# A change to a kernel

A Trainium2 kernel in Tile for eight cores. Each change is traced through the code before it is run; then its result is given, and at the end why.

## The inputs

From the reference program:

~~~python
kernel_name = 'mk_seq_postln_d1_jaxref_r4_3f31a7'
_drawn_inputs = setup_float32
def setup_float32(seed: int=0):
    np.random.seed(seed)
    _w = jnp.asarray
    def _L0_attn_setup():
        import math
        import jax, jax.numpy as jnp
        import numpy as np
        NUM_HEADS = 32
        HIDDEN = 1024
        HEAD_DIM = HIDDEN // NUM_HEADS
        NEG_INF = -1e+30
        def _alibi_slopes(n: int) -> jnp.ndarray:
            cp2 = 2 ** math.floor(math.log2(n))
            base = 2.0 ** (-2.0 ** (-(math.log2(cp2) - 3)))
            slopes = base ** np.arange(1, cp2 + 1, dtype=np.float64)
            if cp2 != n:
                extra_base = 2.0 ** (-2.0 ** (-(math.log2(2 * cp2) - 3)))
                rem = min(cp2, n - cp2)
                extra = extra_base ** np.arange(1, 1 + 2 * rem, 2, dtype=np.float64)
                slopes = np.concatenate([slopes, extra])
            return jnp.asarray(slopes, dtype=jnp.float32)
        key = jax.random.key(0)
        k1, k2, k3 = jax.random.split(key, 3)
        B, S = (2, 512)
        hidden_states = jax.random.normal(k1, (B, S, HIDDEN), dtype=jnp.float32)
        Wqkv = jax.random.normal(k2, (HIDDEN, NUM_HEADS * HEAD_DIM + 2 * HEAD_DIM), dtype=jnp.float32) * 0.02
        Wo = jax.random.normal(k3, (HIDDEN, HIDDEN), dtype=jnp.float32) * 0.02
        return {'hidden_states': hidden_states, 'Wqkv': Wqkv, 'Wo': Wo}
    _L0_attn_in = _L0_attn_setup()
    def _L0_ffn_setup():
        import jax, jax.numpy as jnp
        import numpy as np
        GROUP_SIZE = 128
        QMAX = 7.0
        QMIN = -8.0
        def quantize_dequantize(w):
            out_f, in_f = w.shape
            wg = w.reshape(out_f, in_f // GROUP_SIZE, GROUP_SIZE)
            absmax = jnp.max(jnp.abs(wg), axis=-1, keepdims=True)
            scale = absmax / QMAX
            safe_scale = jnp.where(scale > 0, scale, 1.0)
            q = jnp.clip(jnp.round(wg / safe_scale), QMIN, QMAX)
            wq = q * scale
            return wq.reshape(out_f, in_f)
        key = jax.random.key(0)
        k1, k2, k3 = jax.random.split(key, 3)
        B, S, D_IN, D_OUT = (4, 512, 1024, 1024)
        x = jax.random.normal(k1, (B, S, D_IN), dtype=jnp.float32)
        weight = jax.random.normal(k2, (D_OUT, D_IN), dtype=jnp.float32) * 0.02
        bias = jax.random.normal(k3, (D_OUT,), dtype=jnp.float32) * 0.02
        return {'x': x, 'weight': weight, 'bias': bias}
    _L0_ffn_in = _L0_ffn_setup()
    _d = {'L0_attn_hidden_states': _L0_attn_in['hidden_states'], 'L0_attn_Wqkv': _L0_attn_in['Wqkv'], 'L0_attn_Wo': _L0_attn_in['Wo'], 'L0_ffn_weight': _L0_ffn_in['weight'], 'L0_ffn_bias': _L0_ffn_in['bias']}
    _x0 = _d['L0_attn_hidden_states']
    _d['L0_attn_hidden_states'] = jax.random.normal(jax.random.fold_in(jax.random.key(0), 1), (4, 1024, 1024), dtype=_x0.dtype)
    del _x0
    return _d
def setup_float32(seed=0):
    import zlib
    import numpy as np
    out = dict(_drawn_inputs(seed))
    spreads = {}
    factors = {'L0_ffn_bias': 3.407}
    for name, (base, spread) in spreads.items():
        noise = np.random.default_rng([zlib.crc32(name.encode()), seed]).standard_normal(out[name].shape)
        drawn = base * np.exp(spread * noise) if base else spread * noise
        out[name] = jnp.asarray(drawn.astype(out[name].dtype))
    for name, factor in factors.items():
        out[name] = (out[name] * factor).astype(out[name].dtype)
    return out
def setup_inputs():
    return {k: jnp.asarray(v).astype(jnp.bfloat16) for k, v in setup_float32(0).items()}
~~~

## The kernel

This version passes the check below.

~~~python
import math
import ml_dtypes
import numpy as np
import concourse.bass as bass
from concourse import mybir
from concourse.libnrt import PhysicalAddress, get_dma_mask_from_physical, logical_to_physical_core_id
AF = mybir.ActivationFunctionType
ALU = mybir.AluOpType
AX = mybir.AxisListType
ET = mybir.EngineType
BF = mybir.dt.bfloat16
F32 = mybir.dt.float32
I32 = mybir.dt.int32
H = 1024
NHEAD = 32
D = 32
EPS = 1e-5
MAGIC = 12582912.0
NAUG = 3
def input_shard_spec():
    return {
        "L0_attn_hidden_states": (("core_a", "core_b"), None, None),
        "L0_ffn_weight": (("core_a", "core_b", "hbm"), None),
    }
def _slopes():
    base = 2.0 ** (-(2.0 ** (-(math.log2(NHEAD) - 3))))
    return base ** np.arange(1, NHEAD + 1, dtype=np.float64)
def _split(v, n):
    out, rem = [], np.asarray(v, np.float64)
    for _ in range(n):
        p = rem.astype(np.float32).astype(ml_dtypes.bfloat16)
        out.append(p)
        rem = rem - p.astype(np.float64)
    return out
def _tables():
    bf = ml_dtypes.bfloat16
    p = np.arange(128)
    i = np.arange(64)
    par_tab = np.zeros((2, 128, 256), bf)
    for par in range(2):
        own = (p[:64, None] <= i[None, :])
        oth = (p[:64, None] <= i[None, :]) if par == 1 else (p[:64, None] < i[None, :])
        m = np.concatenate([own, oth], 0).astype(np.float32)
        par_tab[par, :, 0:128] = np.concatenate([m, m], 1).astype(bf)
        kloc = np.concatenate([2 * p[:64], 2 * p[:64] + 1 - 2 * par]).astype(np.float32)
        for r in range(4):
            par_tab[par, 32 * r, 128:256] = kloc.astype(bf)
            par_tab[par, 32 * r + 1, 128:256] = kloc.astype(bf)
            par_tab[par, 32 * r + 2:32 * r + 5, 128:256] = bf(1.0)
    s = _slopes()
    t = np.arange(512)
    am = np.zeros((4, 5, NAUG, 512), bf)
    for h in range(4 * NAUG):
        g, r = divmod(h, 4)
        c = max(0.0, 127.0 * s[h] - 60.0)
        hi, lo = _split(np.full(512, s[h]), 2)
        am[r, 0, g], am[r, 1, g] = hi, lo
        shi = hi.astype(np.float64) + lo.astype(np.float64)
        v = _split(-2.0 * shi * t - c, 3)
        for k in range(3):
            am[r, 2 + k, g] = v[k]
    sel = np.zeros((8, 128, 8), np.float32)
    for r in range(8):
        sel[r, :, r] = 1.0
    eh = np.zeros((2, 128, 8, NHEAD - 4 * NAUG), np.float32)
    for par in range(2):
        kloc = np.concatenate([2 * p[:64] + par, 2 * p[:64] + 1 - par])
        k = kloc[:, None] + 128 * np.arange(8)[None, :]
        eh[par] = np.exp(s[None, None, 4 * NAUG:] * (k[:, :, None] - 512.0))
    return eh.reshape(2, 128, -1), par_tab, am.reshape(4, 5, NAUG * 512), np.eye(128, dtype=np.float32).astype(bf), sel
def kernel(tc, ins, outs):
    nc = tc.nc
    x = ins["L0_attn_hidden_states"]
    wqkv = ins["L0_attn_Wqkv"]
    wo = ins["L0_attn_Wo"]
    wf = ins["L0_ffn_weight"]
    bf_ = ins["L0_ffn_bias"]
    out = outs[0]
    eh_np, par_np, am_np, id_np, sel_np = _tables()
    par_d = nc.inline_tensor(par_np, name="partab")
    am_d = nc.inline_tensor(am_np, name="alitab")
    eh_d = nc.inline_tensor(eh_np, name="ehtab")
    id_d = nc.inline_tensor(id_np, name="identab")
    sel_d = nc.inline_tensor(sel_np, name="seltab")
    SC = D ** -0.5
    pid = nc.sync.partition_id()
    par = pid & 1
    with (
        tc.sbuf_pool(name="wts", bufs=1) as wp,
        tc.sbuf_pool(name="work", bufs=2) as wk,
        tc.psum_pool(name="ps_s", bufs=3) as pss,
        tc.psum_pool(name="ps_g", bufs=2) as psg,
    ):
        xo = [wp.tile([128, H], BF, name=f"xo{j}") for j in range(4)]
        xv = x[0].rearrange("(c two) h -> c two h", two=2)
        wkv = wp.tile([128, 8, 64], BF, name="wkv")
        wq = wp.tile([128, 8, H], BF, name="wq")
        wos = wp.tile([128, 8, H], BF, name="wos")
        ident = wp.tile([128, 128], BF, name="ident")
        ptab = wp.tile([128, 256], BF, name="ptab")
        am = wp.tile([128, NAUG, 512], BF, name="am")
        eh = wp.tile([128, 8, NHEAD - 4 * NAUG], F32, name="eh")
        vh = wp.tile([128, 8, NHEAD - 4 * NAUG, 33], BF, name="vh")
        sel = wp.tile([128, 8], F32, name="sel")
        wsh = wk.tile([128, 8, 128], BF, name="wsh", tag="rq")
        bb = wp.tile([128, H], BF, name="bb")
        wqv = wqkv[:, :].rearrange("(t p) n -> p t n", p=128)
        nc.scalar.dma_start(out=ident[:], in_=id_d[:, :])
        for j in range(4):
            nc.sync.dma_start(out=xo[j][:], in_=xv[128 * j:128 * j + 128, bass.ds(par, 1), :])
            if j == 0:
                nc.sync.dma_start(out=wkv[:], in_=wqv[:, :, H:H + 64])
        nc.sync.dma_start(out=wq[:, :, 0:256], in_=wqv[:, :, 0:256])
        nc.sync.dma_start(out=ptab[:], in_=par_d[bass.ds(par, 1), :, :])
        for r in range(4):
            nc.scalar.dma_start(out=am[32 * r:32 * r + 5, :, :], in_=am_d[r])
        nc.sync.dma_start(out=eh[:], in_=eh_d[bass.ds(par, 1), :, :])
        nc.sync.dma_start(out=sel[:], in_=sel_d[bass.ds(pid, 1), :, :])
        ones = wp.tile([128, 1], BF, name="ones")
        nc.vector.memset(ones[:], 1.0)
        dum = wp.tile([128, 1], F32, name="dum")
        nc.vector.memset(dum[:], 1.0)
        nc.scalar.activation(dum[:], dum[:], AF.Exp)
        def rsqrt(y, v):
            yi, t = y.bitcast(I32), wk.tile([128, 2], F32, name="nwt")
            nc.vector.tensor_single_scalar(yi, v.bitcast(I32), 1, op=ALU.logical_shift_right)
            nc.vector.tensor_scalar(out=yi, in0=yi, scalar1=-1.0, scalar2=float(0x5F3759DF), op0=ALU.mult, op1=ALU.add)
            for _ in range(3):
                nc.vector.scalar_tensor_tensor(out=t[:, 0:1], in0=y, scalar=v, in1=y, op0=ALU.mult, op1=ALU.mult)
                nc.vector.tensor_scalar(out=t[:, 1:2], in0=t[:, 0:1], scalar1=-0.5, scalar2=1.5, op0=ALU.mult, op1=ALU.add)
                nc.vector.tensor_tensor(out=y, in0=y, in1=t[:, 1:2], op=ALU.mult)
        vv = wp.tile([128, 8, 32], BF, name="vv")
        krv = wk.tile([128, 8, 64], BF, name="krv", tag="rT")
        wall = wp.tile([128, 8, 8, 128], BF, name="wall")
        every = [wp.tile([128, 8, H], BF, name=f"every{j}") for j in range(4)]
        fin = xo
        xT = wp.tile([128, 8, 512], BF, name="xT")
        kt = wp.tile([128, 8, 128], BF, name="kt")
        va = wp.tile([128, 8, 33], BF, name="va")
        qt = [wp.tile([128, 512], BF, name=f"qt{g}") for g in range(8)]
        NP = 3
        pt = [wp.tile([128, 4, H], BF, name=f"pt{i}") for i in range(NP)]
        for i in range(NP):
            nc.gpsimd.memset(pt[i][:, :, 0:64], 0.0)
        nc.gpsimd.memset(va[:, :, 32:33], 1.0)
        with tc.collective(replica_groups=[list(range(8))], shared_outs=[krv[:], vv[:], wall[:]] + [e[:] for e in every], sems=14) as cc, tc.manual_schedule(engines={ET.PE}):
            k_sem, w_sem, v_sem = cc.sems[0], cc.sems[1], cc.sems[6]
            wk4 = wk.tile([128, 8, 4, 32], BF, name="wk4", tag="aT")
            nc.vector.tensor_copy(wk4[:], wkv[:, :, None, 0:32].broadcast_to([128, 8, 4, 32]))
            kvp = pss.tile([128, 2, 512], F32, name="kvp", tag="s")
            vps = kvp[0:64, 1, 0:256].rearrange("p (a b) -> p a b", a=8)
            def kvproj(j):
                for t in range(8):
                    nc.tensor.matmul(kvp[:, 0, 128 * j:128 * j + 128], wk4[:, t, :, :].rearrange("p a b -> p (a b)"), xT[:, t, 128 * j:128 * j + 128], start=(j == 0 and t == 0), stop=(t == 7), skip_group_check=True)
                for kb in (2 * j, 2 * j + 1):
                    for t in range(8):
                        nc.tensor.matmul(vps[:, kb, :], xT[:, t, 64 * kb:64 * kb + 64], wkv[:, t, 32:64], start=(kb == 0 and t == 0), stop=(t == 7), skip_group_check=True)
            for j in range(4):
                tp = psg.tile([128, 8, 128], BF, name="tp", tag="gen")
                for t in range(8):
                    nc.tensor.transpose(tp[:, t, :], xo[j][:, 128 * t:128 * t + 128], ident[:])
                eng = nc.vector.tensor_copy if j % 2 == 0 else nc.scalar.copy
                eng(xT[:, :, 128 * j:128 * j + 128], tp[:])
                if j > 0:
                    kvproj(j - 1)
            kvproj(3)
            kto = wk.tile([128, 8, 64], BF, name="kto", tag="rT")
            nc.vector.tensor_scalar(out=kto[:], in0=kvp[:, 0, :].rearrange("p (a b) -> p a b", a=8), scalar1=SC, scalar2=None, op0=ALU.mult)
            nc.scalar.copy(vv[0:64], vps)
            nc.vector.tensor_copy(kt[:, :, 0:64], kto[:])
            for arm in tc.SwitchCoreId([ET.Pool], n=128):
                dst = PhysicalAddress.from_phys(logical_to_physical_core_id(arm.logical ^ 1))
                mask = get_dma_mask_from_physical(arm.pa.phys, dst.phys)
                n = bin(get_dma_mask_from_physical(dst.phys, arm.pa.phys)).count("1")
                cc.remote_dma(krv[:], kto[:], remote_sem=k_sem, pid=dst.pnc, routing_id=dst.rid, dma_engine_mask=mask)
                cc.remote_dma(vv[64:128], vv[0:64], remote_sem=v_sem, pid=dst.pnc, routing_id=dst.rid, dma_engine_mask=mask)
                cc.wait_inc(k_sem, n, acquire=[krv[:]])
                cc.wait_inc(v_sem, n, acquire=[vv[64:128]])
            nc.vector.tensor_copy(kt[:, :, 64:128], krv[:])
            nc.gpsimd.tensor_copy(va[:, :, 0:32], vv[:])
            for h0 in range(256, 1024, 256):
                nc.vector.tensor_copy(wq[:, 0:1, h0:h0 + 1], krv[:, 0:1, 0:1])
                nc.sync.dma_start(out=wq[:, :, h0:h0 + 256], in_=wqv[:, :, h0:h0 + 256])
            nc.vector.tensor_copy(wsh[:, 0:1, 0:1], krv[:, 0:1, 0:1])
            nc.sync.dma_start(out=wsh[:], in_=wf[:, :].rearrange("p (g i) -> p g i", g=8))
            nc.vector.tensor_copy(wos[:, 0:1, 0:1], krv[:, 0:1, 0:1])
            nc.sync.dma_start(out=wos[:], in_=wo[:, :].rearrange("(t p) n -> p t n", p=128))
            nc.sync.dma_start(out=bb[:], in_=bf_[None, :].broadcast_to([128, H]))
            def qproj(g):
                st = {}
                def piece(hh):
                    if hh == 0:
                        st["qp"] = psg.tile([128, 512], F32, name="qp", tag="gen")
                    for t in range(4 * hh, 4 * hh + 4):
                        nc.tensor.matmul(st["qp"][:], wq[:, t, 128 * g:128 * g + 128], xT[:, t, :], start=(t == 0), stop=(t == 7))
                    if hh == 1:
                        nc.vector.tensor_copy(qt[g][:], st["qp"][:])
                return [lambda: piece(0), lambda: piece(1)]
            for f in qproj(0) + qproj(1):
                f()
            for g in range(NAUG, 8):
                h0 = 4 * (g - NAUG)
                nc.gpsimd.tensor_tensor(out=vh[:, :, h0:h0 + 4, :], in0=va[:, :, None, :].broadcast_to([128, 8, 4, 33]), in1=eh[:, :, h0:h0 + 4, None].broadcast_to([128, 8, 4, 33]), op=ALU.mult)
            def wprep():
                amx = wk.tile([128, 8], F32, name="amx", bufs=1)
                nc.vector.tensor_reduce(out=amx[:], in_=wsh[:], axis=AX.X, op=ALU.max, apply_absolute_value=True)
                scl = wk.tile([128, 8], F32, name="scl", bufs=1)
                nc.vector.tensor_scalar(out=scl[:], in0=amx[:], scalar1=1.0 / 7.0, scalar2=None, op0=ALU.mult)
                saf = wk.tile([128, 8], F32, name="saf", bufs=1)
                nc.vector.tensor_scalar(out=saf[:], in0=scl[:], scalar1=0.0, scalar2=None, op0=ALU.is_le)
                nc.vector.tensor_tensor(out=saf[:], in0=saf[:], in1=scl[:], op=ALU.add)
                nc.vector.reciprocal(saf[:], saf[:])
                wf32 = wk.tile([128, 8, 128], F32, name="wf32", tag="u")
                nc.gpsimd.tensor_tensor(out=wf32[:], in0=wsh[:], in1=saf[:, :, None].broadcast_to([128, 8, 128]), op=ALU.mult)
                nc.vector.tensor_scalar(out=wf32[:], in0=wf32[:], scalar1=MAGIC, scalar2=MAGIC, op0=ALU.add, op1=ALU.subtract)
                nc.vector.tensor_scalar(out=wf32[:], in0=wf32[:], scalar1=7.0, scalar2=-8.0, op0=ALU.min, op1=ALU.max)
                nc.gpsimd.tensor_tensor(out=wf32[:], in0=wf32[:], in1=scl[:, :, None].broadcast_to([128, 8, 128]), op=ALU.mult)
                ws = wk.tile([128, 1], F32, name="ws", bufs=1)
                nc.vector.tensor_reduce(out=ws[:], in_=wf32[:], axis=AX.XY, op=ALU.add)
                nc.vector.tensor_scalar(out=ws[:], in0=ws[:], scalar1=-1.0 / H, scalar2=-1.0 / H, op0=ALU.mult, op1=ALU.add)
                idw = wk.tile([128, 8, 128], F32, name="idw", tag="u")
                nc.gpsimd.tensor_tensor(out=idw[:], in0=ident[:, None, :].broadcast_to([128, 8, 128]), in1=sel[:, :, None].broadcast_to([128, 8, 128]), op=ALU.mult)
                wc = wk.tile([128, 8, 128], BF, name="wc", tag="aT")
                nc.vector.scalar_tensor_tensor(out=wc[:], in0=wf32[:], scalar=ws[:, 0:1], in1=idw[:], op0=ALU.add, op1=ALU.add)
                wtp = psg.tile([128, 8, 128], BF, name="wtp", tag="gen")
                for t in range(8):
                    nc.tensor.transpose(wtp[:, t, :], wc[:, t, :], ident[:])
                wT = wk.tile([128, H], BF, name="wT", tag="rT")
                nc.vector.tensor_copy(wT[:], wtp[:].rearrange("p a b -> p (a b)"))
                inc = cc.remote_dma_broadcast_einops(wall[:].rearrange("p r i o -> p r (i o)"), wT[:], remote_sem=w_sem, repeat="R p f -> S p R f")
                cc.wait_inc(w_sem, inc, acquire=[wall[:]])
            npt = [0]
            def attention(j, g, at):
                P = pt[npt[0] % NP]
                npt[0] += 1
                blocks = [(2 * j + 1, 64, 64)] + [(kb, 0, 128) for kb in range(2 * j, -1, -1)]
                units, cur, width = [], [], 0
                for b in blocks:
                    if width + b[2] > 512:
                        units.append(cur)
                        cur, width = [], 0
                    cur.append(b)
                    width += b[2]
                units.append(cur)
                def scores(u, col):
                    n = sum(b[2] for b in u)
                    sp = [pss.tile([128, 2, 512], F32, name="sp", tag="s") for _ in range(2)]
                    o = 0
                    for bi, (kb, c0, w) in enumerate(u):
                        c = 128 * j + c0
                        for r in range(4):
                            nc.tensor.matmul(sp[r // 2][:, r % 2, o:o + w], kt[32 * r:32 * r + 32, kb, :], qt[g][32 * r:32 * r + 32, c:c + w], start=(bi == 0), stop=(g >= NAUG), skip_group_check=True)
                        if g < NAUG:
                            for r in range(4):
                                nc.tensor.matmul(sp[r // 2][:, r % 2, o:o + w], ptab[32 * r:32 * r + 5, 128:256], am[32 * r:32 * r + 5, g, c - 64 * kb:c - 64 * kb + w], start=False, stop=True, skip_group_check=True)
                        o += w
                    for a in range(2):
                        nc.scalar.activation(P[:, 2 * a:2 * a + 2, col:col + n], sp[a][:, :, 0:n], AF.Exp)
                    if col == 64:
                        nc.vector.tensor_tensor(out=P[:, :, 64:192], in0=P[:, :, 64:192], in1=ptab[:, None, 0:128].broadcast_to([128, 4, 128]), op=ALU.mult)
                def pvs():
                    pv = psg.tile([128, 4, 33], F32, name="pv", tag="gen")
                    nb = len(blocks)
                    for r in range(4):
                        for bi, (kb, c0, w) in enumerate(blocks):
                            mv = va[:, kb, :] if g < NAUG else vh[:, kb, 4 * (g - NAUG) + r, :]
                            nc.tensor.matmul(pv[:, r, :], P[:, r, 128 * bi:128 * bi + 128], mv, start=(r == 0 and bi == 0), stop=(bi == nb - 1), skip_group_check=True)
                    rc = wk.tile([128, 4, 1], F32, name="rc", bufs=3)
                    nc.vector.reciprocal(rc[:], pv[:, :, 32:33])
                    nc.vector.tensor_tensor(out=at[:, g, :].rearrange("p (r d) -> p r d", r=4), in0=pv[:, :, 0:32], in1=rc[:].broadcast_to([128, 4, 32]), op=ALU.mult)
                steps, col = [], 64
                for u in units:
                    steps.append(lambda u=u, col=col: scores(u, col))
                    col += sum(b[2] for b in u)
                return steps, pvs
            def post(j, at):
                st = {}
                def tr():
                    tp = psg.tile([128, 8, 128], BF, name="atp", tag="gen")
                    for t in range(8):
                        nc.tensor.transpose(tp[:, t, :], at[:, t, :], ident[:])
                    st["aT"] = wk.tile([128, 8, 128], BF, name="aT")
                    nc.vector.tensor_copy(st["aT"][:], tp[:])
                    st["rT"] = wk.tile([128, 8, 128], BF, name="rT")
                    st["rq"] = wk.tile([128, 8, 128], BF, name="rq")
                def wo_q(q):
                    if q % 2 == 0:
                        st["rp"] = psg.tile([128, 4, 128], F32, name="rp", tag="gen")
                    hh, rp = q // 2, st["rp"]
                    for b in range(2 * (q % 2), 2 * (q % 2) + 2):
                        ho = 4 * hh + b
                        for t in range(8):
                            nc.tensor.matmul(rp[:, b, :], wos[:, t, 128 * ho:128 * ho + 128], st["aT"][:, t, :], start=(t == 0), stop=(t == 7), skip_group_check=True)
                    if q % 2 == 1:
                        sl = slice(4 * hh, 4 * hh + 4)
                        nc.vector.tensor_tensor(out=st["rT"][:, sl, :], in0=rp[:], in1=xT[:, sl, 128 * j:128 * j + 128], op=ALU.add)
                        nc.gpsimd.tensor_tensor(out=st["rq"][:, sl, :], in0=st["rT"][:, sl, :], in1=st["rT"][:, sl, :], op=ALU.mult)
                def stats():
                    sp_ = psg.tile([128, 2], F32, name="stp", tag="gen")
                    for k, src in enumerate((st["rT"], st["rq"])):
                        for t in range(8):
                            nc.tensor.matmul(sp_[:, k:k + 1], src[:, t, :], ones[:], start=(k == 0 and t == 0), stop=(t == 7), skip_group_check=True)
                    mv = wk.tile([128, 2], F32, name="mv")
                    nc.vector.tensor_scalar(out=mv[:], in0=sp_[:], scalar1=1.0 / H, scalar2=None, op0=ALU.mult)
                    v = wk.tile([128, 4], F32, name="vv")
                    nc.vector.tensor_tensor(out=v[:, 0:1], in0=mv[:, 0:1], in1=mv[:, 0:1], op=ALU.mult)
                    nc.vector.scalar_tensor_tensor(out=v[:, 1:2], in0=mv[:, 1:2], scalar=EPS, in1=v[:, 0:1], op0=ALU.add, op1=ALU.subtract)
                    rstd = wk.tile([128, 1], F32, name="rstd")
                    rsqrt(rstd[:], v[:, 1:2])
                    nc.vector.tensor_tensor(out=v[:, 2:3], in0=v[:, 1:2], in1=rstd[:], op=ALU.mult)
                    nc.vector.tensor_scalar(out=v[:, 3:4], in0=v[:, 1:2], scalar1=EPS, scalar2=None, op0=ALU.mult)
                    st["v"] = v
                    st["u"] = wk.tile([128, 2, 512], F32, name="u")
                    st["bs"] = wk.tile([128, 2, 6], F32, name="bs")
                def ffn_q(q):
                    hh = q // 2
                    if q % 2 == 0:
                        st["up"] = psg.tile([128, 512], F32, name="up", tag="gen")
                    up = st["up"]
                    for t in range(4 * (q % 2), 4 * (q % 2) + 4):
                        nc.tensor.matmul(up[:], st["rT"][:, t, :], wall[:, 4 * hh:4 * hh + 4, t, :], start=(t == 0), stop=(t == 7))
                    if q % 2 == 1:
                        nc.vector.scalar_tensor_tensor(out=st["u"][:, hh, :], in0=bb[:, 512 * hh:512 * hh + 512], scalar=st["v"][:, 2:3], in1=up[:], op0=ALU.mult, op1=ALU.add)
                        nc.vector.bn_stats(st["bs"][:, hh, :], st["u"][:, hh, :])
                def ln():
                    ag = wk.tile([128, 2], F32, name="ag")
                    nc.vector.bn_aggr(ag[:], st["bs"][:].rearrange("p a b -> p (a b)"))
                    w = wk.tile([128, 3], F32, name="w3")
                    nc.vector.tensor_tensor(out=w[:, 0:1], in0=ag[:, 1:2], in1=st["v"][:, 3:4], op=ALU.add)
                    rsqrt(w[:, 1:2], w[:, 0:1])
                    nc.vector.tensor_scalar(out=fin[j][:], in0=st["u"][:].rearrange("p a b -> p (a b)"), scalar1=ag[:, 0:1], scalar2=w[:, 1:2], op0=ALU.subtract, op1=ALU.mult)
                def send():
                    sem = cc.sems[2 + j]
                    for arm in tc.SwitchCoreId([ET.Pool, ET.SP], n=128):
                        r = arm.logical % 8
                        if r != 0:
                            dst = PhysicalAddress.from_phys(logical_to_physical_core_id(arm.logical - r))
                            mask = get_dma_mask_from_physical(arm.pa.phys, dst.phys)
                            cc.remote_dma(every[j][:, r, :], fin[j][:], remote_sem=sem, pid=dst.pnc, routing_id=dst.rid, dma_engine_mask=mask)
                        else:
                            n = sum(bin(get_dma_mask_from_physical(logical_to_physical_core_id(arm.logical + s), arm.pa.phys)).count("1") for s in range(1, 8))
                            for s in range(8):
                                if s == 1:
                                    cc.wait_inc(sem, n, acquire=[every[j][:]])
                                ov = out[s // 2].rearrange("(c two) h -> c two h", two=2)
                                nc.sync.dma_start(out=ov[128 * j:128 * j + 128, s % 2, :], in_=fin[j][:] if s == 0 else every[j][:, s, :])
                return [tr] + [lambda q=q: wo_q(q) for q in range(4)] + [lambda: ffn_q(0), stats] + [lambda q=q: ffn_q(q) for q in range(1, 4)] + [ln, send]
            def post_last(at):
                j = 0
                rp = pss.tile([128, 8, 128], F32, name="rp0", tag="s")
                aT = wk.tile([128, 8, 128], BF, name="aT")
                rT = wk.tile([128, 8, 128], BF, name="rT")
                rq = wk.tile([128, 8, 128], BF, name="rq")
                def res():
                    for ho in range(8):
                        nc.tensor.matmul(rp[:, ho, :], ident[:], xT[:, ho, 0:128], start=(ho % 4 == 0), stop=False, skip_group_check=True)
                def tr(g):
                    tp = psg.tile([128, 128], BF, name="atp0", tag="gen")
                    nc.tensor.transpose(tp[:], at[:, g, :], ident[:])
                    nc.vector.tensor_copy(aT[:, g, :], tp[:])
                def wo_g(g):
                    for ho in range(8):
                        nc.tensor.matmul(rp[:, ho, :], wos[:, g, 128 * ho:128 * ho + 128], aT[:, g, :], start=False, stop=(g == 7), skip_group_check=True)
                def tail():
                    nc.scalar.activation(dum[:], dum[:], AF.Sqrt)
                    nc.vector.tensor_copy(rT[:, 0:4, :], rp[:, 0:4, :])
                    nc.scalar.copy(rT[:, 4:8, :], rp[:, 4:8, :])
                    nc.vector.tensor_tensor(out=rq[:, 0:4, :], in0=rT[:, 0:4, :], in1=rT[:, 0:4, :], op=ALU.mult)
                    nc.scalar.activation(rq[:, 4:8, :], rT[:, 4:8, :], AF.Square)
                    sp_ = pss.tile([128, 2], F32, name="stp0", tag="s")
                    ups = [psg.tile([128, 2, 256], F32, name="up0", tag="gen") for _ in range(2)]
                    v = wk.tile([128, 4], F32, name="vv")
                    mv = wk.tile([128, 2], F32, name="mv")
                    u = wk.tile([128, 4, 256], F32, name="u")
                    bs = wk.tile([128, 4, 6], F32, name="bs0")
                    for q in range(4):
                        up = ups[q // 2][:, q % 2, :]
                        for t in range(8):
                            nc.tensor.matmul(up, rT[:, t, :], wall[:, 2 * q:2 * q + 2, t, :], start=(q % 2 == 0 and t == 0), stop=(t == 7), skip_group_check=True)
                        if q == 0:
                            for k, src in enumerate((rT, rq)):
                                for t in range(8):
                                    nc.tensor.matmul(sp_[:, k:k + 1], src[:, t, :], ones[:], start=(k == 0 and t == 0), stop=(t == 7), skip_group_check=True)
                            nc.vector.tensor_scalar(out=mv[:], in0=sp_[:], scalar1=1.0 / H, scalar2=None, op0=ALU.mult)
                            nc.vector.tensor_tensor(out=v[:, 0:1], in0=mv[:, 0:1], in1=mv[:, 0:1], op=ALU.mult)
                            nc.vector.scalar_tensor_tensor(out=v[:, 1:2], in0=mv[:, 1:2], scalar=EPS, in1=v[:, 0:1], op0=ALU.add, op1=ALU.subtract)
                            nc.scalar.activation(v[:, 2:3], v[:, 1:2], AF.Sqrt)
                            nc.vector.tensor_scalar(out=v[:, 3:4], in0=v[:, 1:2], scalar1=EPS, scalar2=None, op0=ALU.mult)
                        nc.vector.scalar_tensor_tensor(out=u[:, q, :], in0=bb[:, 256 * q:256 * q + 256], scalar=v[:, 2:3], in1=up, op0=ALU.mult, op1=ALU.add)
                        nc.vector.bn_stats(bs[:, q, :], u[:, q, :])
                    ag = wk.tile([128, 2], F32, name="ag")
                    nc.vector.bn_aggr(ag[:], bs[:].rearrange("p a b -> p (a b)"))
                    w = wk.tile([128, 3], F32, name="w3")
                    nc.scalar.activation(w[:, 0:1], ag[:, 1:2], AF.Sqrt, bias=v[:, 3:4])
                    nc.vector.reciprocal(w[:, 1:2], w[:, 0:1])
                    nc.vector.scalar_tensor_tensor(out=w[:, 2:3], in0=ag[:, 0:1], scalar=-1.0, in1=w[:, 1:2], op0=ALU.mult, op1=ALU.mult)
                    nc.scalar.activation(fin[0][:, 512:1024], u[:, 2:4, :].rearrange("p a b -> p (a b)"), AF.Identity, bias=w[:, 2:3], scale=w[:, 1:2])
                    nc.vector.tensor_scalar(out=fin[0][:, 0:512], in0=u[:, 0:2, :].rearrange("p a b -> p (a b)"), scalar1=ag[:, 0:1], scalar2=w[:, 1:2], op0=ALU.subtract, op1=ALU.mult)
                    for arm in tc.SwitchCoreId([ET.Pool, ET.SP], n=128):
                        r = arm.logical % 8
                        if r != 0:
                            dst = PhysicalAddress.from_phys(logical_to_physical_core_id(arm.logical - r))
                            mask = get_dma_mask_from_physical(arm.pa.phys, dst.phys)
                            cc.remote_dma(every[j][:, r, :], fin[j][:], remote_sem=cc.sems[6 + r], pid=dst.pnc, routing_id=dst.rid, dma_engine_mask=mask)
                        else:
                            for s in range(8):
                                if s:
                                    n = bin(get_dma_mask_from_physical(logical_to_physical_core_id(arm.logical + s), arm.pa.phys)).count("1")
                                    cc.wait_inc(cc.sems[6 + s], n, acquire=[every[j][:, s, :]])
                                ov = out[s // 2].rearrange("(c two) h -> c two h", two=2)
                                nc.sync.dma_start(out=ov[128 * j:128 * j + 128, s % 2, :], in_=fin[j][:] if s == 0 else every[j][:, s, :])
                return res, tr, wo_g, tail
            fill, nslot = [], [1]
            def slot():
                k = -(-len(fill) // max(nslot[0], 1))
                nslot[0] -= 1
                for _ in range(k):
                    fill.pop(0)()
            late = None
            for j in (3, 2, 1, 0):
                at = wk.tile([128, 8, 128], BF, name="at")
                nu = 2 if j >= 2 else 1
                if j == 0:
                    res, tr0, wo0, tail = post_last(at)
                for g in range(8):
                    steps, pvs = attention(j, g, at)
                    if j == 3:
                        if g + 2 < 8:
                            fill += qproj(g + 2)
                        if g == 3:
                            fill.append(wprep)
                        nslot[0] = nu + 1
                    for s_ in steps:
                        s_()
                        if late is not None:
                            late[0]()
                            if late[1] is not None:
                                fill += late[1]
                                nslot[0] = 8 * (nu + 1)
                            late = None
                            slot()
                        slot()
                    if j == 0:
                        if g == 0:
                            res()
                        if g >= 2:
                            wo0(g - 2)
                        if g >= 1:
                            tr0(g - 1)
                    late = (pvs, post(j, at) if g == 7 and j else None)
            late[0]()
            for f in fill:
                f()
            wo0(6)
            tr0(7)
            wo0(7)
            tail()
~~~

## The check

Each version is built for the chip and then run in the instruction-level simulator with its race detector on. The run must end, and the outputs must be finite and agree with the reference within bounds. A version can fail by a data race, a semaphore race, a deadlock, NaN or inf, wrong values, a read of memory that it has not written, or a refusal by the build. The simulator fills memory that was never written with NaN and refuses most reads of bytes that still belong to an earlier tile. Tile gives a tile its slot at its first write; tiles of one tag take their slots in the order in which the code first writes them, while other ready work may be reordered; a deadlock over slots is found when the kernel is built.

## Change 1, to the kernel above

~~~diff
--- before.py
+++ after.py
@@ -152,7 +152,8 @@
             def kvproj(j):
                 for t in range(8):
                     nc.tensor.matmul(kvp[:, 0, 128 * j:128 * j + 128], wk4[:, t, :, :].rearrange("p a b -> p (a b)"), xT[:, t, 128 * j:128 * j + 128], start=(j == 0 and t == 0), stop=(t == 7), skip_group_check=True)
-                for kb in (2 * j, 2 * j + 1):
+            def vproj():
+                for kb in range(8):
                     for t in range(8):
                         nc.tensor.matmul(vps[:, kb, :], xT[:, t, 64 * kb:64 * kb + 64], wkv[:, t, 32:64], start=(kb == 0 and t == 0), stop=(t == 7), skip_group_check=True)
             for j in range(4):
@@ -164,6 +165,7 @@
                 if j > 0:
                     kvproj(j - 1)
             kvproj(3)
+            vproj()
             kto = wk.tile([128, 8, 64], BF, name="kto", tag="rT")
             nc.vector.tensor_scalar(out=kto[:], in0=kvp[:, 0, :].rearrange("p (a b) -> p a b", a=8), scalar1=SC, scalar2=None, op0=ALU.mult)
             nc.scalar.copy(vv[0:64], vps)
@@ -188,15 +190,14 @@
             nc.sync.dma_start(out=bb[:], in_=bf_[None, :].broadcast_to([128, H]))
             def qproj(g):
                 st = {}
-                def piece(hh):
-                    if hh == 0:
+                def piece(t):
+                    if t == 0:
                         st["qp"] = psg.tile([128, 512], F32, name="qp", tag="gen")
-                    for t in range(4 * hh, 4 * hh + 4):
-                        nc.tensor.matmul(st["qp"][:], wq[:, t, 128 * g:128 * g + 128], xT[:, t, :], start=(t == 0), stop=(t == 7))
-                    if hh == 1:
+                    nc.tensor.matmul(st["qp"][:], wq[:, t, 128 * g:128 * g + 128], xT[:, t, :], start=(t == 0), stop=(t == 7))
+                    if t == 7:
                         nc.vector.tensor_copy(qt[g][:], st["qp"][:])
-                return [lambda: piece(0), lambda: piece(1)]
-            for f in qproj(0) + qproj(1):
+                return [(0.263, lambda t=t: piece(t)) for t in range(8)]
+            for _, f in qproj(0) + qproj(1):
                 f()
             for g in range(NAUG, 8):
                 h0 = 4 * (g - NAUG)
@@ -258,21 +259,27 @@
                         nc.scalar.activation(P[:, 2 * a:2 * a + 2, col:col + n], sp[a][:, :, 0:n], AF.Exp)
                     if col == 64:
                         nc.vector.tensor_tensor(out=P[:, :, 64:192], in0=P[:, :, 64:192], in1=ptab[:, None, 0:128].broadcast_to([128, 4, 128]), op=ALU.mult)
-                def pvs():
-                    pv = psg.tile([128, 4, 33], F32, name="pv", tag="gen")
-                    nb = len(blocks)
+                nb = len(blocks)
+                st = {}
+                def pvs(b0, b1):
+                    if b0 == 0:
+                        st["pv"] = psg.tile([128, 4, 33], F32, name="pv", tag="gen")
+                    pv = st["pv"]
                     for r in range(4):
-                        for bi, (kb, c0, w) in enumerate(blocks):
+                        for bi in range(b0, b1):
+                            kb = blocks[bi][0]
                             mv = va[:, kb, :] if g < NAUG else vh[:, kb, 4 * (g - NAUG) + r, :]
                             nc.tensor.matmul(pv[:, r, :], P[:, r, 128 * bi:128 * bi + 128], mv, start=(r == 0 and bi == 0), stop=(bi == nb - 1), skip_group_check=True)
-                    rc = wk.tile([128, 4, 1], F32, name="rc", bufs=3)
-                    nc.vector.reciprocal(rc[:], pv[:, :, 32:33])
-                    nc.vector.tensor_tensor(out=at[:, g, :].rearrange("p (r d) -> p r d", r=4), in0=pv[:, :, 0:32], in1=rc[:].broadcast_to([128, 4, 32]), op=ALU.mult)
-                steps, col = [], 64
+                    if b1 == nb:
+                        rc = wk.tile([128, 4, 1], F32, name="rc", bufs=3)
+                        nc.vector.reciprocal(rc[:], pv[:, :, 32:33])
+                        nc.vector.tensor_tensor(out=at[:, g, :].rearrange("p (r d) -> p r d", r=4), in0=pv[:, :, 0:32], in1=rc[:].broadcast_to([128, 4, 32]), op=ALU.mult)
+                steps, col, b0 = [], 64, 0
                 for u in units:
-                    steps.append(lambda u=u, col=col: scores(u, col))
+                    steps.append((lambda u=u, col=col: scores(u, col), lambda b0=b0, b1=b0 + len(u): pvs(b0, b1)))
                     col += sum(b[2] for b in u)
-                return steps, pvs
+                    b0 += len(u)
+                return steps, P
             def post(j, at):
                 st = {}
                 def tr():
@@ -283,16 +290,14 @@
                     nc.vector.tensor_copy(st["aT"][:], tp[:])
                     st["rT"] = wk.tile([128, 8, 128], BF, name="rT")
                     st["rq"] = wk.tile([128, 8, 128], BF, name="rq")
-                def wo_q(q):
-                    if q % 2 == 0:
+                def wo_b(ho):
+                    if ho % 4 == 0:
                         st["rp"] = psg.tile([128, 4, 128], F32, name="rp", tag="gen")
-                    hh, rp = q // 2, st["rp"]
-                    for b in range(2 * (q % 2), 2 * (q % 2) + 2):
-                        ho = 4 * hh + b
-                        for t in range(8):
-                            nc.tensor.matmul(rp[:, b, :], wos[:, t, 128 * ho:128 * ho + 128], st["aT"][:, t, :], start=(t == 0), stop=(t == 7), skip_group_check=True)
-                    if q % 2 == 1:
-                        sl = slice(4 * hh, 4 * hh + 4)
+                    rp = st["rp"]
+                    for t in range(8):
+                        nc.tensor.matmul(rp[:, ho % 4, :], wos[:, t, 128 * ho:128 * ho + 128], st["aT"][:, t, :], start=(t == 0), stop=(t == 7), skip_group_check=True)
+                    if ho % 4 == 3:
+                        sl = slice(ho - 3, ho + 1)
                         nc.vector.tensor_tensor(out=st["rT"][:, sl, :], in0=rp[:], in1=xT[:, sl, 128 * j:128 * j + 128], op=ALU.add)
                         nc.gpsimd.tensor_tensor(out=st["rq"][:, sl, :], in0=st["rT"][:, sl, :], in1=st["rT"][:, sl, :], op=ALU.mult)
                 def stats():
@@ -313,13 +318,13 @@
                     st["u"] = wk.tile([128, 2, 512], F32, name="u")
                     st["bs"] = wk.tile([128, 2, 6], F32, name="bs")
                 def ffn_q(q):
-                    hh = q // 2
-                    if q % 2 == 0:
+                    hh = q // 4
+                    if q % 4 == 0:
                         st["up"] = psg.tile([128, 512], F32, name="up", tag="gen")
                     up = st["up"]
-                    for t in range(4 * (q % 2), 4 * (q % 2) + 4):
+                    for t in range(2 * (q % 4), 2 * (q % 4) + 2):
                         nc.tensor.matmul(up[:], st["rT"][:, t, :], wall[:, 4 * hh:4 * hh + 4, t, :], start=(t == 0), stop=(t == 7))
-                    if q % 2 == 1:
+                    if q % 4 == 3:
                         nc.vector.scalar_tensor_tensor(out=st["u"][:, hh, :], in0=bb[:, 512 * hh:512 * hh + 512], scalar=st["v"][:, 2:3], in1=up[:], op0=ALU.mult, op1=ALU.add)
                         nc.vector.bn_stats(st["bs"][:, hh, :], st["u"][:, hh, :])
                 def ln():
@@ -344,7 +349,8 @@
                                     cc.wait_inc(sem, n, acquire=[every[j][:]])
                                 ov = out[s // 2].rearrange("(c two) h -> c two h", two=2)
                                 nc.sync.dma_start(out=ov[128 * j:128 * j + 128, s % 2, :], in_=fin[j][:] if s == 0 else every[j][:, s, :])
-                return [tr] + [lambda q=q: wo_q(q) for q in range(4)] + [lambda: ffn_q(0), stats] + [lambda q=q: ffn_q(q) for q in range(1, 4)] + [ln, send]
+                return ([(0.53, tr)] + [(0.53, lambda q=q: wo_b(q)) for q in range(8)] + [(0.5, stats)]
+                        + [(0.53, lambda q=q: ffn_q(q)) for q in range(8)] + [(0, ln), (0, send)])
             def post_last(at):
                 j = 0
                 rp = pss.tile([128, 8, 128], F32, name="rp0", tag="s")
@@ -361,22 +367,22 @@
                 def wo_g(g):
                     for ho in range(8):
                         nc.tensor.matmul(rp[:, ho, :], wos[:, g, 128 * ho:128 * ho + 128], aT[:, g, :], start=False, stop=(g == 7), skip_group_check=True)
-                def tail():
-                    nc.scalar.activation(dum[:], dum[:], AF.Sqrt)
+                def tail(plast):
+                    nc.scalar.activation(dum[:], plast[:, 0, 64:65], AF.Sqrt)
                     nc.vector.tensor_copy(rT[:, 0:4, :], rp[:, 0:4, :])
                     nc.scalar.copy(rT[:, 4:8, :], rp[:, 4:8, :])
                     nc.vector.tensor_tensor(out=rq[:, 0:4, :], in0=rT[:, 0:4, :], in1=rT[:, 0:4, :], op=ALU.mult)
                     nc.scalar.activation(rq[:, 4:8, :], rT[:, 4:8, :], AF.Square)
-                    sp_ = pss.tile([128, 2], F32, name="stp0", tag="s")
-                    ups = [psg.tile([128, 2, 256], F32, name="up0", tag="gen") for _ in range(2)]
+                    sp_ = psg.tile([128, 2], F32, name="stp0", tag="gen")
+                    ups = [pss.tile([128, 2, 512], F32, name="up0", tag="s") for _ in range(2)]
                     v = wk.tile([128, 4], F32, name="vv")
                     mv = wk.tile([128, 2], F32, name="mv")
                     u = wk.tile([128, 4, 256], F32, name="u")
                     bs = wk.tile([128, 4, 6], F32, name="bs0")
                     for q in range(4):
-                        up = ups[q // 2][:, q % 2, :]
+                        up = ups[q // 2][:, q % 2, 0:256]
                         for t in range(8):
-                            nc.tensor.matmul(up, rT[:, t, :], wall[:, 2 * q:2 * q + 2, t, :], start=(q % 2 == 0 and t == 0), stop=(t == 7), skip_group_check=True)
+                            nc.tensor.matmul(up, rT[:, t, :], wall[:, 2 * q:2 * q + 2, t, :], start=(t == 0), stop=(t == 7))
                         if q == 0:
                             for k, src in enumerate((rT, rq)):
                                 for t in range(8):
@@ -412,10 +418,12 @@
                 return res, tr, wo_g, tail
             fill, nslot = [], [1]
             def slot():
-                k = -(-len(fill) // max(nslot[0], 1))
+                budget = sum(c for c, _ in fill) / max(nslot[0], 1) + 0.13
                 nslot[0] -= 1
-                for _ in range(k):
-                    fill.pop(0)()
+                while fill and (fill[0][0] <= budget or nslot[0] <= 0):
+                    c, f = fill.pop(0)
+                    budget -= c
+                    f()
             late = None
             for j in (3, 2, 1, 0):
                 at = wk.tile([128, 8, 128], BF, name="at")
@@ -423,23 +431,22 @@
                 if j == 0:
                     res, tr0, wo0, tail = post_last(at)
                 for g in range(8):
-                    steps, pvs = attention(j, g, at)
+                    steps, P = attention(j, g, at)
                     if j == 3:
                         if g + 2 < 8:
                             fill += qproj(g + 2)
                         if g == 3:
-                            fill.append(wprep)
-                        nslot[0] = nu + 1
-                    for s_ in steps:
+                            fill.append((0.53, wprep))
+                        nslot[0] = nu
+                    for s_, pv_ in steps:
                         s_()
                         if late is not None:
+                            slot()
                             late[0]()
                             if late[1] is not None:
                                 fill += late[1]
-                                nslot[0] = 8 * (nu + 1)
-                            late = None
-                            slot()
-                        slot()
+                                nslot[0] = 8 * nu - 1
+                        late = (pv_, None)
                     if j == 0:
                         if g == 0:
                             res()
@@ -447,11 +454,12 @@
                             wo0(g - 2)
                         if g >= 1:
                             tr0(g - 1)
-                    late = (pvs, post(j, at) if g == 7 and j else None)
+                    if g == 7 and j:
+                        late = (late[0], post(j, at))
             late[0]()
-            for f in fill:
+            for _, f in fill:
                 f()
             wo0(6)
             tr0(7)
             wo0(7)
-            tail()
+            tail(P)
~~~

### Trace

1. The hunks in order.
 - `kvproj` keeps the K part; `vproj` does all V columns after `kvproj(3)` (tile `kvp`, tag "s", its second bank).
 - `qproj` becomes eight one-matmul pieces with cost 0.263 (tag "gen").
 - `pvs` is split per unit `(b0, b1)`; `pv` (tag "gen") may stay open between calls; `attention` returns `steps, P`.
 - `wo_q` becomes eight `wo_b`; `ffn_q` becomes eight pieces of two matmuls; `stats` moves ahead of the first `ffn_q`.
 - `tail(plast)`: the Sqrt warm-up reads `plast`; `stp0` moves to "gen"; `up0` becomes two two-bank tiles of "s".
 - `slot` spends a cost budget; the main loop pairs each step with the previous PV part and sets new `nslot` values.

2. `kvproj`/`vproj`. K writes `kvp[:, 0, ...]`, bank 0 of the tile, with `start=(j == 0 and t == 0)`. V writes `kvp[0:64, 1, 0:256]`, bank 1, with `start=(kb == 0 and t == 0)`. Is each start still first in its bank? For V, kb=0,t=0 clears bank 1; kb=1..7 find clear bits, overwrite, then add. `xT` is complete: column 64*7+63 = 511 is written at j=3. `nc.scalar.copy(vv[0:64], vps)` follows `vproj()`. The accumulation is sound.

3. `qproj`. Piece 0 makes `qp`, pieces 0..7 add with start at t=0, piece 7 copies. `lambda t=t` binds t. `for _, f in qproj(0) + qproj(1)` unpacks the pairs. In j=3, is `qt[g]` ready before its scores? At g=0 `fill` gets qproj(2) and `nslot` is 2; step 1 has `late` None, so no slot; step 2 has budget 2.104/2+0.13 = 1.18, hence four pieces, and leaves `nslot` 1. At g=1 four remain plus eight of qproj(3); `nslot` is reset to 2; the slot in step 2 drops it to 0, and `nslot[0] <= 0` empties the list. So qt[2] and qt[3] are ready before g=2 and g=3. At g=5 qproj(7) is emptied. `wprep` enters at g=3 and leaves in g=3's second slot, long before `wall` is read in j=2.

4. PV ranges. For j=3 the widths are 64 and seven of 128: unit 1 is 64+3*128=448 (four blocks), unit 2 is 512 (four). For j=2: four and two blocks. For j=1: 448, one unit of four. For j=0: one unit of two. Unit 1 fills P columns 64..511, and `pvs(0, 4)` reads `P[:, r, 0:512]`; columns 0..63 hold the memset zeros. Unit 2 starts at col 512, and `pvs(4, 8)` reads 512..1023. Nothing is read ahead of its exp, and the mask on 64:192 is in unit 1's `scores`. Which `st` holds `pv`? Each `attention` call makes its own.

5. PV accumulation bits. Part 1 begins with `start=(r == 0 and bi == 0)`, clearing the bank; r=1..3 find clear bits and overwrite. Part 2 never has start, and its bits are set, so it adds. The Trainium skill (PSUM page) says a non-first matmul adds where the bit is set and overwrites where it is clear, and that a first one clears only its own bank. Matmuls placed between the parts go to other tiles, hence other banks. The reciprocal and the write to `at` run only when `b1 == nb`.

6. Deadlock over "gen" (two slots). `pv` is open across one slot call, between step 2 of g and step 1 of g+1. A fill tile (`qp`, `rp`, `up`) may be open too. Is there ever a third? Fill items run in list order: `atp` is copied inside `tr`; `rp` closes at ho%4==3; `stp` opens and closes inside `stats`, now with no `up` open; `up` closes at q%4==3. So one fill tile and one `pv` is the maximum. In j=0 `pv` is one unit and closes at once, then `atp0` opens and closes beside one fill tile. `wtp` comes in a step-2 slot, with `pv` of g-1 already closed in step 1.

7. But an open `rp` now spans up to two `pv` tiles. Would a strict rotation give the second `pv` the slot of `rp`, whose closing matmuls come later on PE? The passing kernel answers: at j=2 one item per slot gives `ffn_q(0)` (opens `up`), then a `pv`, then `stats` (opens `stp`), then `ffn_q(1)` closing `up`. Rotation would have put `stp` on `up`'s slot there and blocked. Slots thus come from those that are free, and the new order needs only that.

8. `post` order. `stats` needs all of rT and rq, written by `wo_b(3)` and `wo_b(7)`. `ffn_q(3)` and `ffn_q(7)` read `st["v"]`, `st["u"]`, `st["bs"]`, made in `stats`. t ranges run 0-1, 2-3, 4-5, 6-7 with start at 0 and stop at 7. q=4..7 use hh=1, a new `up`. Good values throughout.

9. Slot counts. Post(3) is added at j=2, g=0, step 1 with `nslot` 15; remaining slots are 1+7*2=15, so the last empties it. Middle: 9.51/15+0.13 = 0.76, one item of 0.53. For j=1 and j=0, `nslot` 7 meets seven slots, g=1..7. Each `send` therefore keeps the order 3, 2, 1, 0 and its own semaphore `cc.sems[2 + j]`; `tail` uses `cc.sems[6 + r]` as before.

10. `late`. At g=7 `late = (late[0], post(j, at))` adds the post work only after the last PV part is issued, so `tr` reads a complete `at`. In j=0, step g issues PV of g-1, then `wo0(g - 2)`, then `tr0(g - 1)`. After the loop `late[0]()` is PV 7, followed by the leftovers, `wo0(6)`, `tr0(7)`, `wo0(7)`.
 For tag aT, at g=1 the budget 9.51/7+0.13 = 1.49 runs `tr` of post(1) before `tr0(0)`; three lifetimes do not overlap beyond two slots, since post(2) ended in j=1.

11. `tail`. "s" has three slots: `rp0` holds one, the two `up0` take those left by the final `sp` pair once their Exp has read them. No order on PE blocks that. `stp0` takes a "gen" slot when PV and `atp0` are done. Each slot is two banks; `ups[q // 2][:, q % 2, 0:256]` gives each q its own bank, so `start=(t == 0)` cannot clear another q's sums. Six plus two banks fill PSUM exactly, as the pool sizes already did.

12. `plast[:, 0, 64:65]`: P of j=0, g=7, column 64, written by Exp and multiplied by the 0/1 mask. Could Sqrt see a negative or unwritten value? It is at least 0 and finite, and written. bf16 in and fp32 `dum` out are ordinary ScalarE operands; `dum` feeds nothing.

13. Weighing. No fault was met. The riskiest new access is the second-half PV matmul into a `pv` left open across other "gen" tiles; `start=(r == 0 and bi == 0)` and at most two open tiles close it. The forecast is a pass, with slot allocation at the build as the residual doubt.

Verdict before the run: it passes the check (chance of passing: 88 in 100).

### Result

The version passed the check.

## Why change 1 passed

A near version deadlocked:

~~~text
concourse.bass_interp.DeadlockException: Deadlock detected!
Tile atp0_3538 (needed by I-3539, InstMatmult from kernel.py::366) is waiting for a slot of tag 'gen' of pool 'ps_g' (bufs=1); all of that tag's slots are held by rp_3517.
If the tiles on a line above must be live at the same time, raise bufs= for their tag or give some of them another tag.
Core 0, ins I-3540, InstTensorCopy from kernel.py::367 deadlocked waiting for instruction I-3539, InstMatmult from kernel.py::366 to complete in instruction I-3540
Core 0, ins I-3543, InstMatmult from kernel.py::254 deadlocked waiting for instruction I-3539, InstMatmult from kernel.py::366 to start in instruction I-3543
[cut]
~~~

From that version to this one:

~~~diff
--- before.py
+++ after.py
@@ -90,6 +90,5 @@
         tc.sbuf_pool(name="work", bufs=2) as wk,
         tc.psum_pool(name="ps_s", bufs=3) as pss,
-        tc.psum_pool(name="ps_g", bufs=1) as psg,
-        tc.psum_pool(name="ps_v", bufs=1) as psv,
+        tc.psum_pool(name="ps_g", bufs=2) as psg,
     ):
         xo = [wp.tile([128, H], BF, name=f"xo{j}") for j in range(4)]
@@ -265,5 +264,5 @@
                 def pvs(b0, b1):
                     if b0 == 0:
-                        st["pv"] = psv.tile([128, 4, 33], F32, name="pv")
+                        st["pv"] = psg.tile([128, 4, 33], F32, name="pv", tag="gen")
                     pv = st["pv"]
                     for r in range(4):
~~~

The place where the two versions part is j=0, g=1. The slot there has a budget of 9.51/7 + 0.13 = 1.49, which runs `tr` and `wo_b(0)` of `post(1)`. `wo_b(0)` opens `rp`, which closes only at `ho % 4 == 3`, in a later slot. In the same g the loop issues the PV of g=0 and then `tr0(0)`, which opens `atp0`.

PE keeps the written order (`tc.manual_schedule(engines={ET.PE})`), so `wo_b(1)` to `wo_b(3)` cannot run ahead to close and free `rp`.

In the near version `ps_g` had `bufs=1` and `pv` had its own pool `psv`. The message says that `atp0_3538` waits for 'gen' and that `rp_3517` holds its only slot; copy I-3540 and matmul I-3543 then wait on I-3539. The separate `psv` slot could not help `atp0`.

Here `tc.psum_pool(name="ps_g", bufs=2)` serves both. In j=0 `pv` is one unit of two blocks, written and consumed before `tr0`, so it and `atp0` take the second slot in turn beside `rp`. In j=3 and j=2 `pv` may stay open across one `slot()`, but fill items open one tile at a time, so two suffice. The rule, from the message and the code: tiles live together must not outnumber the tag's slots. Both versions use 3*2 + 2 = 8 banks.

The trace in hindsight. The forecast was right. Step 6 decided it: one fill tile beside `pv`, and in j=0 `atp0` "beside one fill tile", which is the pair `rp` and `atp0` of the message. Step 10's budget of 1.49 recounts, but that step follows only `tr` and tag aT; the same slot also runs `wo_b(0)` and opens `rp`. Step 13 names the split `pv` as riskiest, while the near run broke on `rp`.

Step 9 is false in one phrase: "Each `send` therefore keeps the order 3, 2, 1, 0". `post` is made only under `if g == 7 and j`, so the sends are 3, 2, 1, and j=0 goes out in `tail`.

The result settles step 13's residual doubt about slot allocation for this kernel's build. How the version behaves on the chip: not run.

To carry over. When PSUM work is cut into finer fill pieces, list for each phase which tiles of a tag are open when the next one is first written on an engine kept in written order, and compare that count with the tag's `bufs`. A separate pool for one tile does not help the others that share the remaining slot if two of those are live together.
